# A change to a kernel

A Trainium2 kernel in raw Bass. Each change is traced through the code before it is run; then its result is given, and at the end why.

## The inputs

From the reference program:

~~~python
kernel_name = 'mk_flamingo_gated_d2_seqx_r8_1d5e99'
~~~

The reference program's inputs, by name, type and shape:

~~~text
x: float32 [64, 64, 128]
ctx_1024: float32 [64, 64, 128]
mask_BxS2_bk0: bool [64, 64]
g_xattn: float32 [2]
g_ffn: float32 [2]
L0_xattn_ln_x_g: float32 [128]
L0_xattn_ln_x_b: float32 [128]
L0_xattn_ln_l_g: float32 [128]
L0_xattn_ln_l_b: float32 [128]
L0_xattn_q_gamma: float32 [64]
L0_xattn_k_gamma: float32 [64]
L0_xattn_W_q: float32 [128, 128]
L0_xattn_W_kv: float32 [128, 256]
L0_xattn_W_out: float32 [128, 128]
L0_xattn_b_out: float32 [128]
L0_ffn_norm_g: float32 [128]
L0_ffn_norm_b: float32 [128]
L0_ffn_slot_g: float32 [128]
L0_ffn_slot_b: float32 [128]
L0_ffn_scale: float32 [1]
L0_ffn_slot_embeds: float32 [16, 64, 128]
L0_ffn_Wg: float32 [16, 128, 256]
L0_ffn_bg: float32 [16, 256]
L0_ffn_Wu: float32 [16, 128, 256]
L0_ffn_bu: float32 [16, 256]
L0_ffn_Wd: float32 [16, 256, 128]
L0_ffn_bd: float32 [16, 128]
L1_xattn_gamma_media: float32 [128]
L1_xattn_beta_media: float32 [128]
L1_xattn_gamma_lat: float32 [128]
L1_xattn_beta_lat: float32 [128]
L1_xattn_Wq: float32 [128, 1024]
L1_xattn_bq: float32 [1024]
L1_xattn_Wkv: float32 [128, 2048]
L1_xattn_bkv: float32 [2048]
L1_xattn_Wo: float32 [1024, 128]
L1_xattn_bo: float32 [128]
L1_ffn_router_w: float32 [8, 128]
L1_ffn_w_gate: float32 [8, 256, 128]
L1_ffn_w_up: float32 [8, 256, 128]
L1_ffn_w_down: float32 [8, 128, 256]
~~~

## The kernel

This version passes the check below. Parts that the changes do not touch are left out, as marked.

~~~python
from contextlib import ExitStack
import concourse.bass as bass
from concourse import mybir
F32 = mybir.dt.float32
F32R = mybir.dt.float32r
U8 = mybir.dt.uint8
U32 = mybir.dt.uint32
ALU = mybir.AluOpType
ACT = mybir.ActivationFunctionType
AX = mybir.AxisListType
P = 128
BATCHES = 64
SEQ = 64
D = 128
PAIRS = BATCHES // 2
OB = 8
OP = OB // 2
OT = OB * SEQ
OCTETS = BATCHES // OB
# ... lines 20 to 22 left out
def need(eng, sem, count):
    if isinstance(count, int) and count <= 0:
        return
    eng.wait_ge(sem, count)
# ... lines 27 to 34 left out
def has_core(o):
    return not (isinstance(o, int) and o < 0)
def has_head(o):
    return not (isinstance(o, int) and o >= OCTETS - 1)
def column(vector):
    return vector.rearrange("(d a) -> d a", a=1)
def all_rows(vector):
    return vector.partition_broadcast(P)
def over(ap, n, at):
    ap = ap.unsqueeze(at)
# ... lines 45 to 50 stand in the diff
        sb = self.sb(keep)
        self.x = sb("x", [P, PAIRS, D])
        self.bn = sb("x_bn", [P, PAIRS, 6])
        self.stats = sb("x_stats", [P, PAIRS, 2])
        self.inv = sb("x_inv", [P, PAIRS])
        self.cstats = sb("ctx_stats", [P, PAIRS, 2])
        self.cinv = sb("ctx_inv", [P, PAIRS])
        self.ident = sb("ident", [P, P])
        self.gates = sb("gates", [P, 4])
        self.stored = keep.enter_context(nc.semaphore("out_stored"))
    def sb(self, ctx):
        def make(name, shape, dt=F32):
            return ctx.enter_context(self.nc.sbuf_tensor(name, shape, dt))
        return make
    def bank(self, ctx, name, shape=None, banks=1):
        shape = shape or [P, 512 * banks]
        return ctx.enter_context(self.nc.psum_tensor(name, shape, F32))
# ... lines 68 to 77 left out
def product3(pe, out, stationary, moving, start=True, stop=True, **more):
    pe.matmul(out, stationary[0], moving[0], start=start, stop=False, **more)
    pe.matmul(out, stationary[0], moving[1], start=False, stop=False, **more)
    return pe.matmul(out, stationary[1], moving[0], start=False, stop=stop, **more)
def tokens(ap):
    return ap.rearrange("(p b) n d -> (b n) p d", b=2)
def stage_start(c):
    nc, ins = c.nc, c.ins
    with ExitStack() as ctx:
        sb, sem = c.sb(ctx), c.sem(ctx)
# ... lines 88 to 92 left out
        def _(sp):
# ... lines 94 to 96 left out
            for g in range(4):
                src = ins["g_ffn" if g % 2 else "g_xattn"][g // 2:g // 2 + 1]
                sp.dma_start(graw[:, g:g + 1], src.partition_broadcast(P)).then_inc(gate_loaded, 16)
        @block.gpsimd
        def _(pool):
            pool.memset(c.ident[:], 0.0).then_inc(zeroed, 1)
# ... lines 103 to 115 left out
def stage_attention0(c):
    nc, ins = c.nc, c.ins
    HEADS, DH = 2, 64
    with ExitStack() as ctx:
        sb, sem = c.sb(ctx), c.sem(ctx)
# ... lines 121 to 131 left out
        bias = sb("mask_bias", [P, BATCHES * SEQ], F32R)
        ones = sb("ones_row0", [P, P], F32R)
        xh, ch = sb("x_hat0", [P, OP, D]), sb("ctx_hat0", [P, OP, D])
# ... lines 135 to 148 left out
        fresh = sb("x_fresh0", [P, OP, D])
        bn = sb("bn_a", [P, OP, 6])
        X, K = c.bank(ctx, "psX", [P, OB, P], 2), c.bank(ctx, "psK", [P, OB // 2, 2 * D], 2)
        S, T = c.bank(ctx, "psS", [P, OB, P], 2), c.bank(ctx, "psT", [P, OB, P], 2)
# ... lines 153 to 156 left out
        s = {n: sem("a_" + n) for n in names.split()}
# ... lines 158 to 206 left out
        def _(dve):
# ... lines 208 to 221 left out
            def finish(o):
                need(dve, s["out_proj"], o + 1)
                need(dve, s["x_biased"], o + 1)
                xo = c.x[:, bass.ds(4 * o, OP), :]
                dve.scalar_tensor_tensor(fresh[:], T[:, 0:OP, :], c.gates[:, 0:1], xo, ALU.mult, ALU.add
                                         ).then_inc(s["x_new"], 1)
                keep_fresh(c, dve, o, fresh, bn, s["x_new"], s["bn"])
# ... lines 229 to 290 left out
        def _(act):
# ... lines 292 to 297 left out
            def body(o, par):
                h = o + 1
                if has_head(o):
# ... lines 301 to 303 left out
                    act.activation(kvin[:, :, SEQ:P], X[:, OP:OB, :].rearrange("p t (b n) -> p (t b) n", b=2),
                                   ACT.Identity, bias=cols[:, 3:4], scale=cols[:, 2:3]).then_inc(s["kv_in"], 1)
                    act.activation(lat[:], X[:, OP:OB, :], ACT.Identity, bias=cols[:, 3:4], scale=cols[:, 2:3]
                                   ).then_inc(s["kv_in"], 1)
                    act.activation(kvin[:, :, 0:SEQ], X[:, 0:OP, :].rearrange("p t (b n) -> p (t b) n", b=2),
                                   ACT.Identity, bias=cols[:, 1:2], scale=cols[:, 0:1]).then_inc(s["kv_in"], 1)
                if has_core(o):
                    for g in range(2):
                        r = half_of(g)
                        need(act, s["shifted"], 2 * o + g + 1)
                        act.activation(pr[:, r, :], pr[:, r, :], ACT.Exp).then_inc(s["exped"], 1)
                if has_head(o):
# ... lines 316 to 319 left out
                    act.copy(kv[1 - par][:, 0:OB // 2, :], K[:]).then_inc(s["kv_copied"], 1)
# ... lines 321 to 323 left out
                    act.copy(q[:], X[:, 0:OP, :]).then_inc(s["q_copied"], 1)
                if has_head(o):
                    need(act, s["kv_proj"], 2 * h + 2)
                    act.copy(kv[1 - par][:, OB // 2:OB, :], K[:]).then_inc(s["kv_copied"], 1)
                if has_core(o):
                    need(act, s["pt"], o + 1)
                    need(act, s["av"], o)
                    for g in range(2):
                        act.copy(pT[:, half_of(g), :], T[:, half_of(g), :]).then_inc(s["probsT"], 1)
# ... lines 333 to 337 left out
                if has_core(o):
# ... lines 339 to 341 left out
                    act.copy(oT[DH:P, :, :], S[DH:P, :, SEQ:P]).then_inc(s["oT_ready"], 1)
                if has_head(o):
                    need(act, s["kt"], h + 1)
                    need(act, s["sim"], 2 * (h - 1))
                    act.activation(kT[1 - par][:], X[:], ACT.Identity, scale=gam[:, 1:2]).then_inc(s["kT_ready"], 1)
# ... lines 347 to 356 left out
        def _(pe):
            pe.wait_ge(s["wq_loaded"], 48)
            def body(o, par):
                h = o + 1
                if has_head(o):
# ... lines 362 to 368 left out
                    last.then_inc(s["tx"], 1)
                if has_core(o):
                    need(pe, s["kT_ready"], o + 1)
                    need(pe, s["qT_ready"], o + 1)
                    if isinstance(o, int) and o == 0:
                        pe.wait_ge(s["ones_ready"], 3)
# ... lines 375 to 414 left out
                if has_head(o):
# ... lines 416 to 422 left out
                    for p in range(OP):
                        last = pe.transpose(K[:, p // 2, (p % 2) * D:(p % 2 + 1) * D], qn[:, p, :], c.ident[:])
                    last.then_inc(s["qt"], 1)
            walk(pe, body)
def stage_experts0(c):
    nc, ins = c.nc, c.ins
    E, F = 16, 2 * P
# ... lines 430 to 444 stand in the diff
        bcol = sb("b_cols", [P, 2, EH])
        ng, nb = sb("norm_g", [P, D]), sb("norm_b", [P, D])
# ... lines 447 to 461 stand in the diff
        eo = [sb(f"expert_out{i}", [P, OP, D]) for i in range(2)]
        fresh, bn = sb("x_fresh1", [P, OP, D]), sb("bn_b", [P, OP, 6])
        G = [c.bank(ctx, f"psG{i}") for i in range(2)]
        U = [c.bank(ctx, f"psU{i}") for i in range(2)]
        OUT, DN = c.bank(ctx, "psOut", [P, OP, D]), c.bank(ctx, "psDown", [P, OP, D])
# ... lines 467 to 477 stand in the diff
        work = gel[0][:, 0:2 * PAIRS].rearrange("p (a t) -> p a t", a=2)
        sbn = gel[1][:, 0:6 * CH].rearrange("p (t n) -> p t n", n=6)
        se_raw = hid[0][:].rearrange("p a (b d) -> p (a b) d", d=D)
        se_hat = hid[1][:].rearrange("p a (b d) -> p (a b) d", d=D)
# ... lines 482 to 487 stand in the diff
                         .rearrange("(c p) d -> p c d", p=P)).then_inc(s["slots_loaded"], 16)
            for n, name in enumerate(("slot_g", "slot_b")):
                sp.dma_start(slot_cols[:, n:n + 1], column(ins["L0_ffn_" + name])).then_inc(s["vecs_loaded"], 16)
            sp.dma_start(slot_cols[:, 2:3], all_rows(ins["L0_ffn_scale"])).then_inc(s["vecs_loaded"], 16)
            sp.dma_start(ng[:], all_rows(ins["L0_ffn_norm_g"])).then_inc(s["vecs_loaded"], 16)
            sp.dma_start(nb[:], all_rows(ins["L0_ffn_norm_b"])).then_inc(s["vecs_loaded"], 16)
            for n, name in enumerate(("bg", "bu")):
                sp.dma_start(b_rows[:, n, :], ins["L0_ffn_" + name].rearrange("e (h f) -> (e h) f", h=2)
                             ).then_inc(s["rows_loaded"], 16)
            sp.dma_start(wg_raw[:], ins["L0_ffn_Wg"].rearrange("e d f -> d e f")).then_inc(s["wg_loaded"], 16)
            sp.dma_start(wu_raw[:], ins["L0_ffn_Wu"].rearrange("e d f -> d e f")).then_inc(s["wu_loaded"], 16)
            sp.dma_start(wd[:], ins["L0_ffn_Wd"].rearrange("e (h f) o -> f e h o", h=2)).then_inc(s["wd_loaded"], 16)
            for e in range(2):
                sp.dma_start(bd[e * SEQ:(e + 1) * SEQ, :, :],
                             ins["L0_ffn_bd"].rearrange("(c e) d -> e c d", e=2)[e].partition_broadcast(SEQ)
# ... lines 503 to 514 stand in the diff
                        need(pool, s["tx"], o)
                        t = xn[1 - par]
# ... lines 517 to 524 stand in the diff
        @block.vector
        def _(dve):
            x_stats(c, dve, s["aggr"])
            dve.wait_ge(s["slots_loaded"], 16)
            for t in range(CH):
                dve.bn_stats(sbn[:, t, :], se_raw[:, t, :]).then_inc(s["slot_bn"], 1)
            for t in range(CH):
                dve.wait_ge(s["slot_bn"], t + 1)
                dve.bn_aggr(sst[:, t, :], sbn[:, t, :]).then_inc(s["slot_aggr"], 1)
            dve.wait_ge(s["slot_aggr"], CH)
            norm_scales(dve, work, [(c.stats, True), (sst, False)], s["inv_a"])
            dve.wait_ge(s["inv_b"], 2)
            dve.reciprocal(c.inv[:], work[:, 0, 0:PAIRS]).then_inc(s["inv_done"], 1)
            dve.reciprocal(sinv[:], work[:, 1, 0:CH]).then_inc(s["inv_done"], 1)
            dve.wait_ge(s["inv_done"], 2)
            for t in range(CH):
                dve.tensor_scalar(se_hat[:, t, :], se_raw[:, t, :], sst[:, t, 0:1], sinv[:, t:t + 1],
                                  ALU.subtract, ALU.mult).then_inc(s["slot_hat"], 1)
            dve.wait_ge(s["b_t"], 1)
            dve.tensor_copy(bcol[:], DN[:, 0, 0:2 * EH]).then_inc(s["b_ready"], 1)
# ... lines 545 to 553 stand in the diff
                q = 4 * k + 2 * e + half
                need(dve, s["up"], q + 1)
                need(dve, s["gelu"], q + 1)
                need(dve, s["down"], 2 * k)
                dve.scalar_tensor_tensor(hid[e][:, half, :], U[half][:], bcol[:, 1, 4 * ch + 2 * e + half:][:, 0:1],
                                         gel[half][:], ALU.add, ALU.mult).then_inc(s["hidden"], 1)
            def expert_out(k, g, ch):
                need(dve, s["down"], 2 * k + g + 1)
# ... lines 562 to 594 stand in the diff
                            t = 4 * (o + 1) + p
# ... lines 596 to 604 stand in the diff
                        need(dve, s["up"], 4 * k)
                        for b in range(2):
                            hi, lo = (sl[i][n][:].rearrange("p e (t b) n -> p e t b n", b=2)[:, :, :, b, :] for n in (0, 1))
# ... lines 608 to 643 stand in the diff
                act.wait_ge(s["inv_a"], n + 1)
                act.activation(work[:, n, 0:wide], work[:, n, 0:wide], ACT.Sqrt).then_inc(s["inv_b"], 1)
            act.wait_ge(s["slot_gb"], 1)
            act.wait_ge(s["slot_tx"], 1)
            act.activation(se_T, M[:].rearrange("p a n -> p (a n)"), ACT.Identity, bias=slot_gb[:, 1:2],
                           scale=slot_gb[:, 0:1]).then_inc(s["slot_T"], 1)
# ... lines 650 to 658 stand in the diff
                q = 4 * k + 2 * e + half
                need(act, s["gate"], q + 1)
# ... lines 661 to 685 stand in the diff
                        need(act, s["sl_lo"], k)
                        for b in range(2):
# ... lines 688 to 708 stand in the diff
            pe.wait_ge(s["rows_loaded"], 32)
            for n in range(2):
                last = pe.transpose(DN[:, 0, n * EH:(n + 1) * EH], b_rows[:, n, :], c.ident[0:EH, 0:EH])
            last.then_inc(s["b_t"], 1)
            pe.wait_ge(s["slot_hat"], CH)
            for t in range(CH):
                last = pe.transpose(M[:, t // OP, (t % OP) * P:(t % OP + 1) * P], se_hat[:, t, :], c.ident[:])
            last.then_inc(s["slot_tx"], 1)
            pe.wait_ge(s["slot_lo"], 1)
# ... lines 718 to 723 stand in the diff
                need(pe, s["sl_lo"], k + 1)
                x = [sl[ch % 2][n][:, e, :, :].rearrange("p b n -> p (b n)") for n in (0, 1)]
                cols = slice(half * P, (half + 1) * P)
                need(pe, s["gelu"], q - 1)
                product3(pe, G[half][:], [w[:, 2 * ch + e, cols] for w in wg], x).then_inc(s["gate"], 1)
                need(pe, s["hidden"], q - 1)
                product3(pe, U[half][:], [w[:, 2 * ch + e, cols] for w in wu], x).then_inc(s["up"], 1)
            def down(k, g, ch):
                need(pe, s["eo_ready"], 2 * k + g)
                for half in range(2):
                    need(pe, s["hidden"], 4 * k + 3 + half)
                    for j in range(OP):
                        b = OP * g + j
                        for e in range(2):
                            last = pe.matmul(DN[e * SEQ:(e + 1) * SEQ, j, :], hid[e][:, half, b * SEQ:(b + 1) * SEQ],
                                             wd[:, 2 * ch + e, half, :], start=(half == 0 and j == 0), stop=(half == 1),
                                             skip_group_check=True)
                last.then_inc(s["down"], 1)
            def combine(k, g, ch, o=None):
                need(pe, s["eo_ready"], 2 * k + g + 1)
                if g == 0:
                    need(pe, s["ct_ready"], k + 1)
                first = ch == 0 and g == 0
                if first:
# ... lines 748 to 780 stand in the diff
                        need(pe, s["sl_lo"], k + 1)
                        e = eb[i][:].rearrange("p (t b) n -> p t (b n)", b=2)
# ... lines 783 to 836 stand in the diff
    H = 8
    HP = H // 2
    SCALE = float(D) ** -0.5
    with ExitStack() as ctx:
        sb, sem = c.sb(ctx), c.sem(ctx)
# ... lines 842 to 845 left out
        a = [sb(f"A_{n}", [P, H, D], F32R) for n in ("hi", "lo")]
# ... lines 847 to 854 left out
        xh, ch = sb("x_hat2", [P, OP, D]), sb("ctx_hat2", [P, OP, D])
        kvT = [sb(f"kv_inT{i}", [P, OB, P]) for i in range(2)]
        kvN = [sb(f"kv_in2_{i}", [P, OB, D]) for i in range(2)]
        lat = [sb(f"latents_{n}", [P, OB, SEQ], F32R) for n in ("hi", "lo")]
# ... lines 859 to 863 left out
        fresh, bn = sb("x_fresh2", [P, D]), sb("bn_c", [P, 6])
        S = [c.bank(ctx, f"psS{i}", [P, HP, P]) for i in range(2)]
        X = c.bank(ctx, "psX2", [P, OB, P], 2)
        Q, T = c.bank(ctx, "psQ"), c.bank(ctx, "psT2", [P, HP, P])
        Y, O = c.bank(ctx, "psY"), c.bank(ctx, "psO2")
        WX = [(X[:, 0:HP, :], X[:, HP:H, :]), (S[0][:], S[1][:]), (T[:], Q[:].rearrange("p (h d) -> p h d", h=HP))]
# ... lines 870 to 876 left out
        def exists(o, j, back):
            return not isinstance(o, int) or 0 <= OB * o + j - back < BATCHES
# ... lines 879 to 890 left out
        def _(sp):
            sp.dma_start(b_rows[:, 0, :], ins["L1_xattn_bq"].rearrange("(h d) -> h d", h=H)).then_inc(s["rows_loaded"], 16)
            sp.dma_start(b_rows[:, 1, :], ins["L1_xattn_bkv"][H * D:2 * H * D].rearrange("(h d) -> h d", h=H)
                         ).then_inc(s["rows_loaded"], 16)
# ... lines 895 to 904 left out
        def _(pool):
            pool.wait_ge(s["b_ready"], 1)
            pool.tensor_copy(bv_all[:], over(b_cols[:, 1, :], P, 2)).then_inc(s["bv_ready"], 1)
            pool.wait_ge(s["bo_ready"], 1)
            pool.tensor_scalar(gbo[:], bo[:], c.gates[:, 2:3], None, ALU.mult).then_inc(s["gbo_ready"], 1)
            pool.wait_ge(s["gbo_ready"], 1)
            def slot(o, par, j):
                n = o * OB + j
                if exists(o, j, 1):
                    need(pool, s["row_inv"], n)
                    p = pr[(j - 1) % 4]
                    pool.tensor_tensor(p[:], p[:], over(rs[:], P, 2), ALU.mult).then_inc(s["normed"], 1)
                if j == 0 and has_head(o):
                    need(pool, s["x_hat"], o + 2)
                    xo = c.x[:, bass.ds(4 * (o + 1), OP), :]
                    pool.tensor_tensor(xo, xo, over(gbo[:], OP, 1), ALU.add).then_inc(s["x_biased"], 1)
# ... lines 921 to 928 left out
        def _(dve):
# ... lines 930 to 932 left out
            dve.reciprocal(c.inv[:], work[:, 0, :]).then_inc(s["inv_done"], 1)
            dve.wait_ge(s["inv_done"], 1)
            def hats(h):
# ... lines 936 to 940 left out
                last.then_inc(s["x_hat"], 1)
# ... lines 942 to 956 left out
            dve.tensor_copy(a_raw[:], X[:]).then_inc(s["a_raw"], 1)
            dve.wait_ge(s["cq_prod"], 1)
            dve.tensor_scalar(cq[:], Y[:, 0:H], SCALE, None, ALU.mult).then_inc(s["cq_ready"], 1)
            dve.wait_ge(s["a_hi"], 1)
            dve.tensor_tensor(a[1][:], a_raw[:], a[0][:].bitcast(F32), ALU.subtract).then_inc(s["a_lo"], 1)
# ... lines 962 to 974 left out
                    dve.tensor_tensor(pr[j % 4][:], S[j % 2][:], over(nmax[j % 2][:], P, 2), ALU.add).then_inc(s["shifted"], 1)
# ... lines 976 to 995 left out
        def _(act):
# ... lines 997 to 1002 left out
            def q_out(o, par, h):
# ... lines 1004 to 1006 left out
                act.activation(qT[1 - par][:, :, h, :], Q[:].rearrange("p (b n) -> p b n", b=OB), ACT.Identity,
                               bias=cq[:, h:h + 1], scale=SCALE).then_inc(s["q_ready"], 1)
# ... lines 1009 to 1043 left out
        def _(pe):
# ... lines 1045 to 1049 left out
            for w in range(3):
                for h in range(H):
                    src = wq[:, h, :] if w == 0 else wkv[:, (w - 1) * H + h, :]
# ... lines 1053 to 1132 left out
def stage_experts1(c):
    nc, ins = c.nc, c.ins
    E, HALVES = 8, 2
    WB = E * HALVES // OP
    TAKEN = -3e38
    with ExitStack() as ctx:
        sb, sem = c.sb(ctx), c.sem(ctx)
        raw = [sb(f"w_{n}_raw1", [P, E * HALVES, P]) for n in ("gate", "up", "down")]
        wgu = [[sb(f"w_{n}T_{m}1", [P, E * HALVES, P], F32R) for m in ("hi", "lo")] for n in ("gate", "up")]
        wd = sb("w_downT1", [P, E * HALVES, D])
        r_raw = sb("router_raw", [E, D])
        rw = [sb(f"routerT_{m}", [P, E], F32R) for m in ("hi", "lo")]
        work = sb("inv_work3", [P, 1, PAIRS])
        xh = [sb(f"x_hat3_{i}", [P, OP, D]) for i in range(2)]
        lnT = [sb(f"x_normedT3_{m}", [P, OCTETS, OT], F32R) for m in ("hi", "lo")]
# ... lines 1148 to 1151 left out
        top, first = sb("top", [P, 2, PAIRS]), sb("first", [P, PAIRS])
# ... lines 1153 to 1156 left out
        G = [c.bank(ctx, f"psG3_{i}") for i in range(2)]
        U = [c.bank(ctx, f"psU3_{i}") for i in range(2)]
# ... lines 1159 to 1161 left out
        WX = [G[0], U[0], G[1], U[1]]
# ... lines 1163 to 1191 left out
        def _(dve):
# ... lines 1193 to 1199 left out
            def x_hat(o):
# ... lines 1201 to 1258 left out
            def add(o, e):
# ... lines 1260 to 1282 left out
        def _(act):
# ... lines 1284 to 1296 left out
            for k in range(3 * WB):
                act.wait_ge(s["wt"], k + 1)
                r = slice(k % WB * OP, (k % WB + 1) * OP)
                src = WX[k % 4][:].rearrange("p (a b) -> p a b", b=P)
# ... lines 1301 to 1317 left out
        def _(pe):
# ... lines 1319 to 1360 left out
            def down(o, e):
                q = E * o + e
                need(pe, s["hidden"], 2 * (q + 1))
                if isinstance(o, int) and q < 2:
                    pe.wait_ge(s["copied"], 1)
                need(pe, s["added"], q - 1)
                for t in range(OP):
                    for half in range(HALVES):
                        last = pe.matmul(Y[e % 2][:, t, :], hid[e % 2][:, half, t * P:(t + 1) * P],
                                         wd[:, HALVES * e + half, :], start=(half == 0), stop=(half == 1))
                last.then_inc(s["down"], 1)
# ... lines 1372 to 1388 left out
def keep_fresh(c, dve, o, fresh, bn, made, bn_done):
    need(dve, made, o + 1)
    for p in range(OP):
        dve.bn_stats(bn[:, p, :], fresh[:, p, :]).then_inc(bn_done, 1)
    dve.tensor_scalar(c.x[:, bass.ds(4 * o, OP), :], fresh[:], 1.0, None, ALU.mult)
    need(dve, bn_done, 4 * o + 4)
    dve.tensor_scalar(c.bn[:, bass.ds(4 * o, OP), :], bn[:], 1.0, None, ALU.mult)
# ... lines 1396 to 1408 left out
def kernel(**inputs):
# ... lines 1410 to 1414 left out
    for name, value in inputs.items():
        a = np.ascontiguousarray(value)
        arrays[f"in_{name}"] = a
        ins[name] = nc.dram_tensor(f"in_{name}", a.shape, mybir.dt.from_np(a.dtype), kind="ExternalInput").ap()
# ... lines 1419 to 1422 left out
~~~

## The check

Each version is built for the chip and then run in the instruction-level simulator with its race detector on. The run must end, and the outputs must be finite and agree with the reference within bounds. A version can fail by a data race, a semaphore race, a deadlock, NaN or inf, wrong values, a read of memory that it has not written, or a refusal by the build. The simulator fills memory that was never written with NaN and refuses most reads of bytes that still belong to an earlier tile.

## Change 1, to the kernel above

~~~diff
--- before.py
+++ after.py
@@ -45,6 +45,8 @@
     shape = list(ap.shape)
     shape[at] = n
     return ap.to_broadcast(shape)
+def lined_up(nc):
+    return (nc.sbuf_base + 31) // 32 * 32
 class Chip:
     def __init__(self, nc, ins, out, keep):
         self.nc, self.ins, self.out, self.keep = nc, ins, out, keep
@@ -430,15 +432,17 @@
     CH = E // 2
     EH = 2 * E
     LAST = CH * OCTETS - 1
+    EARLY = ((), (), (), (), (2,), (), (5,), (7,))
+    LATE = ((), (), (0,), (1,), (3,), (4,), (6,), ())
     with ExitStack() as ctx:
         sb, sem = c.sb(ctx), c.sem(ctx)
-        def pair(n):
-            at = (nc.sbuf_base + 31) // 32 * 32
-            return sb(n + "_raw", [P, E, F]), nc.alloc_sbuf_tensor_at(n + "_lo", [P, E, F], F32R, offset=at)
-        wg_raw, a_ = pair("w_gate")
-        wu_raw, b_ = pair("w_up")
-        wg = [sb("w_gate_hi", [P, E, F], F32R)[:], a_[:]]
-        wu = [sb("w_up_hi", [P, E, F], F32R)[:], b_[:]]
+        wg_hi, wu_hi = sb("w_gate_hi", [P, E, F], F32R), sb("w_up_hi", [P, E, F], F32R)
+        wg_at = lined_up(nc)
+        wg_raw = sb("w_gate_raw", [P, E, F])
+        wu_at = lined_up(nc)
+        wu_raw = sb("w_up_raw", [P, E, F])
+        wg = [wg_hi, nc.alloc_sbuf_tensor_at("w_gate_lo", [P, E, F], F32R, offset=wg_at)]
+        wu = [wu_hi, nc.alloc_sbuf_tensor_at("w_up_lo", [P, E, F], F32R, offset=wu_at)]
         wd = sb("w_down", [P, E, 2, D])
         seT = [sb(f"slotsT_{n}", [P, E * SEQ], F32R) for n in ("hi", "lo")]
         bd = sb("b_down", [P, CH, D])
@@ -447,15 +451,20 @@
         slot_cols = sb("slot_cols", [P, 3])
         slot_gb = sb("slot_gb", [P, 2])
         sst, sinv = sb("slot_stats", [P, CH, 2]), sb("slot_inv", [P, CH])
+        ones = sb("ones_col", [P, 1])
         xh = sb("x_hat1", [P, OP, D])
         xn = [sb(f"x_normed1_{i}", [P, OP, D]) for i in range(2)]
-        lnT = [[sb(f"x_normedT_{n}{i}", [P, OT], F32R) for n in ("hi", "lo")] for i in range(2)]
-        ca = [sb(f"combine{i}", [P, OP, E * SEQ]) for i in range(2)]
-        na, ra = sb("neg_max_c", [P, OP]), [sb(f"combine_inv{i}", [P, OP]) for i in range(2)]
+        lnT = [sb(f"x_normedT_{n}", [P, OT], F32R) for n in ("hi", "lo")]
+        raw = sb("logits0", [P, CH, OT])
+        nm = sb("neg_max_d", [P, CH, OB])
+        top = sb("top_over_chunks", [P, OT])
+        mtok, mb = sb("max_c", [P, OP]), sb("max_c_row", [P, OT])
         eb = [sb(f"dispatchT{i}", [P, OB, SEQ]) for i in range(2)]
-        nm, rb = sb("neg_max_d", [P, OB]), sb("dispatch_inv", [P, OB])
+        rb = sb("dispatch_inv", [P, OB])
         dn = sb("dispatch", [P, OP, P])
-        ct = [sb(f"combineT{i}", [P, OP, P]) for i in range(2)]
+        ct = [sb(f"combineT{i}", [P, OP, P]) for i in range(4)]
+        total = sb("combine_sum", [P, OP, P])
+        ra = sb("combine_inv", [P, OP])
         sl = [[sb(f"slots_{n}{i}", [P, 2, OB, SEQ], F32R) for n in ("hi", "lo")] for i in range(2)]
         gel = [sb(f"gelu{i}", [P, OT]) for i in range(2)]
         hid = [sb(f"hidden{i}", [P, 2, OT]) for i in range(2)]
@@ -467,11 +476,12 @@
         M = c.bank(ctx, "psM", [P, 2, 512], 2)
         M0 = M[:, 0, :]
         M1 = M[:, 1, :].rearrange("p (t s) -> p t s", t=OP)
-        names = ("wg_loaded wu_loaded wd_loaded slots_loaded vecs_loaded rows_loaded split_hi split_lo "
+        G0 = G[0][:].rearrange("p (t s) -> p t s", t=OP)
+        names = ("wg_loaded wu_loaded wd_loaded slots_loaded vecs_loaded rows_loaded split_hi split_lo ones_ready "
                  "aggr inv_a inv_b inv_done slot_bn slot_aggr slot_gb slot_hat slot_tx slot_T slot_hi slot_lo b_t b_ready "
-                 "x_hat x_scaled x_normed tx lnT_hi lnT_lo la la_max la_exp la_inv la_gated lb lb_max lb_shifted lb_exp "
-                 "lb_sum lb_inv eb_normed td d_ready ct_t ct_ready sl sl_hi sl_lo gate up gelu hidden down eo_ready "
-                 "combined x_new bn")
+                 "x_hat x_scaled x_normed tx lnT_hi lnT_lo lb lb_max raw top_t mtok mb mb_ready "
+                 "shifted eb_exp eb_sum eb_inv eb_normed td d_ready sl sl_hi sl_lo ct_sub ct_ready ct_summed "
+                 "den den_inv den_gated gate up gelu hidden down eo_ready combined x_new bn")
         s = {n: sem("b_" + n) for n in names.split()}
         block = ctx.enter_context(nc.Block())
         b_rows = eo[0][0:EH, 0:2, :]
@@ -482,6 +492,8 @@
         se_T = hid[0][:].rearrange("p a n -> p (a n)")
         def exists(o, ch, ahead):
             return not isinstance(o, int) or 0 <= CH * o + ch + ahead <= LAST
+        def score_bank(o, n):
+            return M0 if has_core(o) else (M0, M[:, 1, :], G[0][:], G[1][:])[n % 4]
         @block.sync
         def _(sp):
             sp.dma_start(se_raw, ins["L0_ffn_slot_embeds"].rearrange("e s d -> (e s) d")
@@ -503,12 +515,35 @@
                              ).then_inc(s["wd_loaded"], 16)
         @block.gpsimd
         def _(pool):
+            pool.memset(ones[:], 1.0).then_inc(s["ones_ready"], 1)
             pool.wait_ge(s["vecs_loaded"], 16 * 5)
             pool.tensor_scalar(slot_gb[:], slot_cols[:, 0:2], slot_cols[:, 2:3], None, ALU.mult
                                ).then_inc(s["slot_gb"], 1)
+            def shift_combine(o, ch):
+                k = o * CH + ch
+                need(pool, s["mb_ready"], o + 1)
+                need(pool, s["raw"], k + 1)
+                need(pool, s["combined"], 2 * (k - 3))
+                need(pool, s["ct_summed"], k - 3)
+                pool.tensor_tensor(ct[ch % 4][:].rearrange("p t n -> p (t n)"), raw[:, ch, :], mb[:], ALU.subtract
+                                   ).then_inc(s["ct_sub"], 1)
+            def sum_combine(o, ch):
+                k = o * CH + ch
+                need(pool, s["ct_ready"], k + 1)
+                if ch == 0:
+                    need(pool, s["den"], o)
+                    pool.tensor_copy(total[:], ct[ch % 4][:]).then_inc(s["ct_summed"], 1)
+                else:
+                    need(pool, s["ct_summed"], k)
+                    pool.tensor_tensor(total[:], total[:], ct[ch % 4][:], ALU.add).then_inc(s["ct_summed"], 1)
             def body(o, par):
                 for ch in range(CH):
                     k = o * CH + ch
+                    if has_core(o):
+                        if ch == 0:
+                            shift_combine(o, 0)
+                        if ch < CH - 1:
+                            shift_combine(o, ch + 1)
                     if ch == 0 and has_head(o):
                         need(pool, s["x_hat"], o + 2)
                         need(pool, s["sl"], 8 * o)
@@ -517,8 +552,13 @@
                         pool.tensor_tensor(t[:], xh[:], over(ng[:], OP, 1), ALU.mult).then_inc(s["x_scaled"], 1)
                         need(pool, s["x_scaled"], o + 2)
                         pool.tensor_tensor(t[:], t[:], over(nb[:], OP, 1), ALU.add).then_inc(s["x_normed"], 1)
+                    if has_core(o):
+                        if ch == 0:
+                            sum_combine(o, 0)
+                        if ch < CH - 1:
+                            sum_combine(o, ch + 1)
                     if exists(o, ch, 2):
-                        need(pool, s["lb_inv"], k + 3)
+                        need(pool, s["eb_inv"], k + 3)
                         e = eb[ch % 2]
                         pool.tensor_tensor(e[:], e[:], over(rb[:], SEQ, 2), ALU.mult).then_inc(s["eb_normed"], 1)
             walk(pool, body)
@@ -545,9 +585,9 @@
             dve.wait_ge(s["slot_hi"], 1)
             dve.tensor_tensor(seT[1][:], se_T, seT[0][:].bitcast(F32), ALU.subtract).then_inc(s["slot_lo"], 1)
             dve.wait_ge(s["split_hi"], 1)
-            dve.tensor_tensor(wg[1], wg_raw[:], wg[0].bitcast(F32), ALU.subtract).then_inc(s["split_lo"], 1)
+            dve.tensor_tensor(wg[1][:], wg_raw[:], wg[0][:].bitcast(F32), ALU.subtract).then_inc(s["split_lo"], 1)
             dve.wait_ge(s["split_hi"], 2)
-            dve.tensor_tensor(wu[1], wu_raw[:], wu[0].bitcast(F32), ALU.subtract).then_inc(s["split_lo"], 1)
+            dve.tensor_tensor(wu[1][:], wu_raw[:], wu[0][:].bitcast(F32), ALU.subtract).then_inc(s["split_lo"], 1)
             dve.wait_ge(s["split_lo"], 2)
             dve.wait_ge(s["wd_loaded"], 48)
             def hidden(k, e, ch, half):
@@ -562,33 +602,31 @@
                 need(dve, s["combined"], 2 * k + g - 1)
                 dve.tensor_tensor(eo[g][:], DN[:], over(bd[:, ch, :], OP, 1), ALU.add
                                   ).then_inc(s["eo_ready"], 1)
-            def finish(o, par):
+            def column_max(o, n):
+                j = 8 * (o + 1) + n
+                need(dve, s["lb"], j + 1)
+                if n == 1:
+                    need(dve, s["top_t"], o + 1)
+                    need(dve, s["raw"], j)
+                if n > 0:
+                    need(dve, s["lb_max"], j)
+                    dve.tensor_tensor(top[:], raw[:, 0, :] if n == 1 else top[:], score_bank(o, n), ALU.max)
+                dve.tensor_reduce(nm[:, n, :], score_bank(o, n).rearrange("p (b n) -> p b n", b=OB), AX.X, ALU.max,
+                                  negate=True).then_inc(s["lb_max"], 1)
+            def finish(o):
                 need(dve, s["combined"], 2 * CH * (o + 1))
                 need(dve, s["x_normed"], o + 1)
+                need(dve, s["den_gated"], o + 1)
                 for p in range(OP):
-                    last = dve.scalar_tensor_tensor(fresh[:, p, :], OUT[:, p, :], ra[par][:, p:p + 1],
+                    last = dve.scalar_tensor_tensor(fresh[:, p, :], OUT[:, p, :], ra[:, p:p + 1],
                                                     c.x[:, 4 * o + p, :], ALU.mult, ALU.add)
                 last.then_inc(s["x_new"], 1)
-                keep_fresh(c, dve, o, fresh, bn, s["x_new"], s["bn"])
             def body(o, par):
                 for ch in range(CH):
                     k = o * CH + ch
-                    if has_core(o):
-                        hidden(k, 0, ch, 0)
-                        if exists(o, ch, -1):
-                            expert_out(k - 1, 1, (ch - 1) % CH)
-                    if exists(o, ch, 2):
-                        e = eb[ch % 2]
-                        need(dve, s["lb"], k + 3)
-                        scores = M0.rearrange("p (b n) -> p b n", b=OB)
-                        dve.tensor_reduce(nm[:], scores, AX.X, ALU.max, negate=True).then_inc(s["lb_max"], 1)
-                        need(dve, s["lb_max"], k + 3)
-                        need(dve, s["td"], k + 1)
-                        dve.tensor_tensor(e[:], scores, over(nm[:], SEQ, 2), ALU.add).then_inc(s["lb_shifted"], 1)
-                    if has_core(o):
-                        hidden(k, 0, ch, 1)
-                        if ch == 0 and not (isinstance(o, int) and o == 0):
-                            finish(o - 1, 1 - par)
+                    done = ch == 0 and not (isinstance(o, int) and o <= 0)
+                    if has_core(o) and exists(o, ch, -1):
+                        expert_out(k - 1, 1, (ch - 1) % CH)
                     if ch == 0 and has_head(o):
                         need(dve, s["x_normed"], o + 1)
                         for p in range(OP):
@@ -596,9 +634,50 @@
                             last = dve.tensor_scalar(xh[:, p, :], c.x[:, t, :], c.stats[:, t, 0:1],
                                                      c.inv[:, bass.ds(t, 1)], ALU.subtract, ALU.mult)
                         last.then_inc(s["x_hat"], 1)
+                    if has_head(o):
+                        for n in EARLY[ch]:
+                            column_max(o, n)
+                    if has_core(o):
+                        hidden(k, 0, ch, 0)
+                        hidden(k, 0, ch, 1)
+                    if exists(o, ch, 2):
+                        n = (ch + 2) % CH
+                        need(dve, s["raw"], k + 3)
+                        need(dve, s["lb_max"], k + 3)
+                        need(dve, s["td"], k + 1)
+                        dve.tensor_tensor(eb[ch % 2][:], raw[:, n, :].rearrange("p (b n) -> p b n", b=OB),
+                                          over(nm[:, n, :], SEQ, 2), ALU.add).then_inc(s["shifted"], 1)
                     if has_core(o):
                         hidden(k, 1, ch, 0)
                         hidden(k, 1, ch, 1)
+                    if has_head(o):
+                        for n in LATE[ch]:
+                            column_max(o, n)
+                        if ch == 1:
+                            need(dve, s["lnT_hi"], o + 2)
+                            need(dve, s["lb"], 8 * (o + 1))
+                            dve.tensor_tensor(lnT[1][:], G[0][:], lnT[0][:].bitcast(F32), ALU.subtract
+                                              ).then_inc(s["lnT_lo"], 1)
+                        if ch == CH - 1:
+                            need(dve, s["top_t"], o + 2)
+                            need(dve, s["mb"], o + 1)
+                            dve.tensor_reduce(mtok[:], G0, AX.X, ALU.max).then_inc(s["mtok"], 1)
+                    if done:
+                        finish(o - 1)
+                    if has_core(o):
+                        expert_out(k, 0, ch)
+                    if has_core(o) and ch == CH - 1:
+                        need(dve, s["den"], o + 1)
+                        need(dve, s["x_new"], o)
+                        dve.reciprocal(ra[:], U[0][:, 0:OP]).then_inc(s["den_inv"], 1)
+                        need(dve, s["den_inv"], o + 1)
+                        dve.tensor_scalar(ra[:], ra[:], c.gates[:, 1:2], None, ALU.mult).then_inc(s["den_gated"], 1)
+                    if exists(o, ch, 2):
+                        need(dve, s["eb_exp"], k + 3)
+                        need(dve, s["eb_normed"], k + 2)
+                        dve.tensor_reduce(rb[:], eb[ch % 2][:], AX.X, ALU.add).then_inc(s["eb_sum"], 1)
+                        need(dve, s["eb_sum"], k + 3)
+                        dve.reciprocal(rb[:], rb[:]).then_inc(s["eb_inv"], 1)
                     if exists(o, ch, 1):
                         i = (ch + 1) % 2
                         need(dve, s["sl_hi"], k + 2)
@@ -608,36 +687,12 @@
                             last = dve.tensor_tensor(
                                 lo, M[:, b, :].rearrange("p (t e n) -> p e t n", t=OP, e=2), hi.bitcast(F32), ALU.subtract)
                         last.then_inc(s["sl_lo"], 1)
-                    if has_core(o):
-                        expert_out(k, 0, ch)
-                    if ch == 1 and has_head(o):
-                        need(dve, s["lnT_hi"], o + 2)
-                        need(dve, s["la"], 4 * o)
-                        need(dve, s["lb"], 8 * o)
-                        t = lnT[1 - par]
-                        dve.tensor_tensor(t[1][:], M0, t[0][:].bitcast(F32), ALU.subtract).then_inc(s["lnT_lo"], 1)
-                    if 2 <= ch < 2 + OP and has_head(o):
-                        p = ch - 2
-                        need(dve, s["la"], 4 * (o + 1) + p + 1)
-                        need(dve, s["la_exp"], 4 * (o + 1) + p)
-                        dve.tensor_reduce(na[:, p:p + 1], M[:].rearrange("p a n -> p (a n)"), AX.X, ALU.max, negate=True
-                                          ).then_inc(s["la_max"], 1)
-                        if p == OP - 1:
-                            need(dve, s["la_exp"], 4 * (o + 2))
-                            r = ra[1 - par]
-                            dve.reciprocal(r[:], r[:]).then_inc(s["la_inv"], 1)
-                            need(dve, s["la_inv"], o + 2)
-                            dve.tensor_scalar(r[:], r[:], c.gates[:, 1:2], None, ALU.mult).then_inc(s["la_gated"], 1)
-                    if exists(o, ch, 2):
-                        e = eb[ch % 2]
-                        need(dve, s["lb_exp"], k + 3)
-                        need(dve, s["eb_normed"], k + 2)
-                        dve.tensor_reduce(rb[:], e[:], AX.X, ALU.add).then_inc(s["lb_sum"], 1)
-                        need(dve, s["lb_sum"], k + 3)
-                        dve.reciprocal(rb[:], rb[:]).then_inc(s["lb_inv"], 1)
+                    if done:
+                        keep_fresh(c, dve, o - 1, fresh, bn, s["x_new"], s["bn"])
             walk(dve, body)
             expert_out(LAST, 1, CH - 1)
-            finish(OCTETS - 1, 1)
+            finish(OCTETS - 1)
+            keep_fresh(c, dve, OCTETS - 1, fresh, bn, s["x_new"], s["bn"])
         @block.scalar
         def _(act):
             for n, wide in enumerate((PAIRS, CH)):
@@ -650,9 +705,9 @@
             act.wait_ge(s["slot_T"], 1)
             act.copy(seT[0][:], se_T).then_inc(s["slot_hi"], 1)
             act.wait_ge(s["wg_loaded"], 16)
-            act.copy(wg[0], wg_raw[:]).then_inc(s["split_hi"], 1)
+            act.copy(wg[0][:], wg_raw[:]).then_inc(s["split_hi"], 1)
             act.wait_ge(s["wu_loaded"], 16)
-            act.copy(wu[0], wu_raw[:]).then_inc(s["split_hi"], 1)
+            act.copy(wu[0][:], wu_raw[:]).then_inc(s["split_hi"], 1)
             act.wait_ge(s["b_ready"], 1)
             act.wait_ge(s["split_lo"], 2)
             def gelu(k, e, ch, half):
@@ -661,25 +716,46 @@
                 need(act, s["hidden"], q - 1)
                 act.activation(gel[half][:], G[half][:], ACT.Gelu, bias=bcol[:, 0, 4 * ch + 2 * e + half:][:, 0:1]
                                ).then_inc(s["gelu"], 1)
+            def keep_raw(o, n):
+                j = 8 * (o + 1) + n
+                need(act, s["lb"], j + 1)
+                need(act, s["shifted"], j - 7)
+                need(act, s["ct_sub"], j - 7)
+                act.copy(raw[:, n, :], score_bank(o, n)).then_inc(s["raw"], 1)
+            def exp_combine(o, ch):
+                k = o * CH + ch
+                need(act, s["ct_sub"], k + 1)
+                act.activation(ct[ch % 4][:], ct[ch % 4][:], ACT.Exp).then_inc(s["ct_ready"], 1)
             def body(o, par):
                 for ch in range(CH):
                     k = o * CH + ch
                     i = (ch + 1) % 2
+                    if has_head(o):
+                        for n in EARLY[ch]:
+                            keep_raw(o, n)
                     if has_core(o):
-                        gelu(k, 0, ch, 0)
-                        gelu(k, 0, ch, 1)
+                        for e in range(2):
+                            for half in range(2):
+                                gelu(k, e, ch, half)
+                    if has_head(o):
+                        for n in LATE[ch]:
+                            keep_raw(o, n)
                     if exists(o, ch, 1):
                         need(act, s["td"], k + 2)
                         need(act, s["sl"], k + 1)
                         act.copy(dn[:], M1).then_inc(s["d_ready"], 1)
+                    if ch == 1 and has_head(o):
+                        need(act, s["tx"], o + 2)
+                        need(act, s["lb"], 8 * (o + 1))
+                        act.copy(lnT[0][:], G[0][:]).then_inc(s["lnT_hi"], 1)
+                    if exists(o, ch, 2):
+                        need(act, s["shifted"], k + 3)
+                        act.activation(eb[ch % 2][:], eb[ch % 2][:], ACT.Exp).then_inc(s["eb_exp"], 1)
                     if has_core(o):
-                        gelu(k, 1, ch, 0)
-                    if exists(o, ch, 1):
-                        need(act, s["ct_t"], k + 2)
-                        need(act, s["combined"], 2 * k)
-                        act.copy(ct[i][:], M1).then_inc(s["ct_ready"], 1)
-                    if has_core(o):
-                        gelu(k, 1, ch, 1)
+                        if ch == 0:
+                            exp_combine(o, 0)
+                        if ch < CH - 1:
+                            exp_combine(o, ch + 1)
                     if exists(o, ch, 1):
                         need(act, s["sl"], k + 2)
                         need(act, s["up"], 4 * k)
@@ -688,21 +764,10 @@
                             hi = sl[i][0][:].rearrange("p e (t b) n -> p e t b n", b=2)[:, :, :, b, :]
                             last = act.copy(hi, M[:, b, :].rearrange("p (t e n) -> p e t n", t=OP, e=2))
                         last.then_inc(s["sl_hi"], 1)
-                    if ch == 1 and has_head(o):
-                        need(act, s["tx"], o + 2)
-                        need(act, s["la"], 4 * o)
-                        need(act, s["lb"], 8 * o)
-                        act.copy(lnT[1 - par][0][:], M0).then_inc(s["lnT_hi"], 1)
-                    if exists(o, ch, 2):
-                        need(act, s["lb_shifted"], k + 3)
-                        act.activation(eb[ch % 2][:], eb[ch % 2][:], ACT.Exp).then_inc(s["lb_exp"], 1)
-                    if 2 <= ch < 2 + OP and has_head(o):
-                        p = ch - 2
-                        need(act, s["la_max"], 4 * (o + 1) + p + 1)
-                        need(act, s["ct_t"], 8 * o)
-                        need(act, s["x_new"], o)
-                        act.activation(ca[1 - par][:, p, :], M[:].rearrange("p a n -> p (a n)"), ACT.Exp,
-                                       bias=na[:, p:p + 1], accum_out=ra[1 - par][:, p:p + 1]).then_inc(s["la_exp"], 1)
+                    if ch == CH - 1 and has_head(o):
+                        need(act, s["mb"], o + 2)
+                        need(act, s["ct_sub"], 8 * (o + 1))
+                        act.copy(mb[:], G[1][:]).then_inc(s["mb_ready"], 1)
             walk(act, body)
         @block.tensor
         def _(pe):
@@ -718,6 +783,16 @@
             pe.wait_ge(s["b_ready"], 1)
             pe.wait_ge(s["split_lo"], 2)
             pe.wait_ge(s["wd_loaded"], 48)
+            pe.wait_ge(s["ones_ready"], 1)
+            def scores(o, n):
+                j = 8 * (o + 1) + n
+                need(pe, s["lnT_hi"], o + 2)
+                need(pe, s["lnT_lo"], o + 2)
+                back = 1 if has_core(o) else 4
+                need(pe, s["raw"], j + 1 - back)
+                need(pe, s["lb_max"], j + 1 - back)
+                product3(pe, score_bank(o, n), [w[:, n * P:(n + 1) * P] for w in seT], [w[:] for w in lnT]
+                         ).then_inc(s["lb"], 1)
             def gate_up(k, e, ch, half):
                 q = 4 * k + 2 * e + half
                 need(pe, s["sl_hi"], k + 1)
@@ -748,33 +823,34 @@
                     need(pe, s["x_new"], o)
                 for j in range(OP):
                     t, r = 2 * g + j // 2, slice(j % 2 * SEQ, (j % 2 + 1) * SEQ)
-                    last = pe.matmul(OUT[r, t, :], ct[ch % 2][:, t, r], eo[g][:, j, :], start=first and j < 2,
+                    last = pe.matmul(OUT[r, t, :], ct[ch % 4][:, t, r], eo[g][:, j, :], start=first and j < 2,
                                      stop=(ch == CH - 1), skip_group_check=True)
                 last.then_inc(s["combined"], 1)
             def body(o, par):
                 for ch in range(CH):
                     k = o * CH + ch
                     i = (ch + 1) % 2
+                    if has_head(o):
+                        for n in EARLY[ch]:
+                            need(pe, s["sl_hi"], k + 1)
+                            need(pe, s["sl_lo"], k + 1)
+                            scores(o, n)
                     if has_core(o):
-                        gate_up(k, 0, ch, 0)
-                        if exists(o, ch, -1):
-                            down(k - 1, 1, (ch - 1) % CH)
-                            combine(k - 1, 0, (ch - 1) % CH, o)
-                    if exists(o, ch, 2):
-                        need(pe, s["sl_hi"], k + 1)
-                        need(pe, s["sl_lo"], k + 1)
+                        if ch == 0:
+                            need(pe, s["mtok"], o + 1)
+                            need(pe, s["mb_ready"], o + 1)
+                            need(pe, s["den_inv"], o)
                         if ch == 2 and has_head(o):
                             need(pe, s["lnT_hi"], o + 2)
                             need(pe, s["lnT_lo"], o + 2)
-                        if 3 <= ch <= 6 and has_head(o):
-                            need(pe, s["la_exp"], 4 * (o + 1) + ch - 2)
-                        need(pe, s["lb_shifted"], k + 2)
-                        c2 = (ch + 2) % CH
-                        ln = lnT[par if ch < CH - 2 else 1 - par]
-                        product3(pe, M0, [w[:, c2 * P:(c2 + 1) * P] for w in seT], [w[:] for w in ln]
-                                 ).then_inc(s["lb"], 1)
-                    if has_core(o):
-                        gate_up(k, 0, ch, 1)
+                        for e in range(2):
+                            for half in range(2):
+                                gate_up(k, e, ch, half)
+                    if has_head(o):
+                        for n in LATE[ch]:
+                            scores(o, n)
+                    if has_core(o) and exists(o, ch, -1):
+                        combine(k - 1, 1, (ch - 1) % CH)
                     if exists(o, ch, 1):
                         need(pe, s["eb_normed"], k + 2)
                         need(pe, s["sl_hi"], k + 1)
@@ -783,54 +859,49 @@
                         for t in range(OP):
                             last = pe.transpose(M1[:, t, :], e[:, t, :], c.ident[:])
                         last.then_inc(s["td"], 1)
+                    if ch == 1 and has_head(o):
+                        need(pe, s["x_normed"], o + 2)
+                        need(pe, s["gelu"], 4 * k + 3)
+                        for t in range(OP):
+                            last = pe.transpose(G0[:, t, :], xn[1 - par][:, t, :], c.ident[:])
+                        last.then_inc(s["tx"], 1)
+                    if ch == CH - 1 and has_head(o):
+                        need(pe, s["lb_max"], 8 * (o + 2))
+                        need(pe, s["gelu"], 4 * k + 3)
+                        for t in range(OP):
+                            last = pe.transpose(G0[:, t, :], top[:, t * P:(t + 1) * P], c.ident[:])
+                        last.then_inc(s["top_t"], 1)
+                    if ch == CH - 1 and has_core(o):
+                        need(pe, s["ct_summed"], 8 * (o + 1))
+                        need(pe, s["hidden"], 4 * k + 3)
+                        for t in range(OP):
+                            last = pe.matmul(U[0][:, t:t + 1], total[:, t, :], ones[:], start=True, stop=True)
+                        last.then_inc(s["den"], 1)
                     if has_core(o):
-                        if exists(o, ch, -1):
-                            combine(k - 1, 1, (ch - 1) % CH)
-                        gate_up(k, 1, ch, 0)
+                        down(k, 0, ch)
                     if exists(o, ch, 1):
                         need(pe, s["d_ready"], k + 2)
-                        src = ca[par if ch < CH - 1 else 1 - par]
-                        c1 = (ch + 1) % CH
-                        if c1 == 0:
-                            need(pe, s["la_exp"], 4 * (o + 2))
-                        for t in range(OP):
-                            last = pe.transpose(M1[:, t, :], src[:, t, c1 * P:(c1 + 1) * P], c.ident[:])
-                        last.then_inc(s["ct_t"], 1)
-                    if has_core(o):
-                        gate_up(k, 1, ch, 1)
-                    if exists(o, ch, 1):
-                        need(pe, s["ct_ready"], k + 2)
-                        if exists(o, ch, 2):
-                            need(pe, s["lb_shifted"], k + 3)
+                        if has_head(o):
+                            n = 8 * (o + 1) + max(sum(EARLY[:ch + 1] + LATE[:ch + 1], ()), default=-1) + 1
+                            need(pe, s["raw"], n)
+                            need(pe, s["lb_max"], n)
                         src = xn[par if ch < CH - 1 else 1 - par]
                         for b in range(OB):
                             r = slice((b % 2) * SEQ, (b % 2 + 1) * SEQ)
                             last = pe.matmul(M[:, b % 2, (b // 2) * P:(b // 2 + 1) * P], src[r, b // 2, :],
                                              dn[r, b // 2, :], start=True, stop=True)
                         last.then_inc(s["sl"], 1)
+                    if ch == CH - 1 and has_head(o):
+                        need(pe, s["mtok"], o + 2)
+                        need(pe, s["gelu"], 4 * k + 4)
+                        for t in range(OP):
+                            last = pe.matmul(G[1][:, t * P:(t + 1) * P], mtok[:, t:t + 1].to_broadcast([P, P]), c.ident[:],
+                                             start=True, stop=True)
+                        last.then_inc(s["mb"], 1)
                     if has_core(o):
-                        down(k, 0, ch)
-                    if ch == 1 and has_head(o):
-                        need(pe, s["x_normed"], o + 2)
-                        need(pe, s["sl_hi"], k + 2)
-                        need(pe, s["sl_lo"], k + 2)
-                        for t in range(OP):
-                            last = pe.transpose(M[:, 0, t * P:(t + 1) * P], xn[1 - par][:, t, :], c.ident[:])
-                        last.then_inc(s["tx"], 1)
-                    if 2 <= ch < 2 + OP and has_head(o):
-                        p = ch - 2
-                        need(pe, s["sl_hi"], k + 2)
-                        need(pe, s["sl_lo"], k + 2)
-                        need(pe, s["lnT_hi"], o + 2)
-                        need(pe, s["lnT_lo"], o + 2)
-                        need(pe, s["la_exp"], 4 * (o + 1) + p)
-                        for half in range(2):
-                            last = product3(pe, M[:, half, :], [w[:, p * P:(p + 1) * P] for w in lnT[1 - par]],
-                                            [w[:, half * 512:(half + 1) * 512] for w in seT])
-                        last.then_inc(s["la"], 1)
+                        down(k, 1, ch)
+                        combine(k, 0, ch, o)
             walk(pe, body)
-            down(LAST, 1, CH - 1)
-            combine(LAST, 0, CH - 1)
             combine(LAST, 1, CH - 1)
 def stage_attention1(c):
     nc, ins = c.nc, c.ins
~~~

### Trace

1. Hunks in order.
 - `lined_up`; the weight hi/raw/lo tensors are allocated in another order, lo still over raw.
 - SBUF: one `lnT` pair instead of two; `ca` and `na` go; `raw`, `top`, `mtok`, `mb`, `total`, `ones` and four `ct` come.
 - `G0` views bank G[0]; semaphore names change; `score_bank` is M0 with a core, else M0, M[:,1], G[0], G[1] by `n % 4`.
 - Pool: `shift_combine`, `sum_combine`. DVE: `column_max`, `mtok`, denominator, split `finish`. ACT: `keep_raw`, `exp_combine`, `mb` copy. PE: `scores`, `tx` and `top_t` in G[0], `mb` in G[1], `den` in U[0], reordered `down` and `combine`.

2. Space and aliases. Leaving: `ca` 32 KiB and one `lnT` pair 4 KiB. Arriving: `raw` 16, `ct` +4, `top` 2, `mb` 2, `total` 2 KiB and small tiles. The stage shrinks. `wg_at` is taken just before `w_gate_raw`, so lo overlays raw exactly; the elementwise subtract over its own input existed before.

3. Arithmetic. `scores` gives slots by 512 tokens. `top` is the maximum over chunks, its transpose is tokens by slots, and `mtok` is [P,4]. `matmul(G[1].., mtok broadcast, ident)` gives out[m, tok] = mtok[tok], a row maximum on every partition. `ct = exp(raw - mb)` keeps slots on partitions, as `combine` expects. `total.T @ ones` is the sum over all 1024 slots per token. Operands are fp32 or, for `scores`, float32r from SBUF, outputs go to PSUM, and Pool touches only SBUF. The values hold.

4. Chunk order. EARLY and LATE give ch2:0, ch3:1, ch4:2,3, ch5:4, ch6:5,6, ch7:7. At ch6 the `shifted` for chunk 8(o+1)+0 needs `raw` 8(o+1)+1, filled at ch2. Can `keep_raw` overwrite a live chunk? `need(act, s["shifted"], j - 7)` and `ct_sub` at `j - 7` cover chunk j-8. `nm[:, 7]` is rewritten at ch7 and last used at ch5, on the same queue. No live value is lost.

5. `ct` slots. Chunk k reuses the slot of k-4; `combined` 2(k-3) and `ct_summed` k-3 are exactly its last readers. `total` is refilled after `den` o; `mb` waits for `ct_sub` 8(o+1); `mtok` waits for the previous `mb` matmul.

6. Prologue o=-1. Could `top_t` overwrite G[0] before ACT has read chunk 6? Its own wait is `lb_max` 8. PE first issues td for chunk 0, needing `eb_normed` 1, which needs `eb_inv` 1 and `eb_exp` 1; ACT issues that exp after `keep_raw(6)` on its FIFO queue. So the read of G[0] is ordered. For G[1], `sl` waits for `raw` 8 before `mb`. td into M[:,1] is covered by the same chain for chunk 5.

7. Steady banks. `tx` in G[0] waits for `gelu` 4k+3, meaning index 4k+2 has been read; at ch2 PE waits for `lnT_hi` and `lnT_lo` before the next gate. At ch0 PE waits for `mtok`, `mb_ready` and `den_inv`, protecting G[0], G[1], U[0]. `den` waits for `hidden` 4k+3, the last reader of U[0]. M0 is rewritten by `sl` only after `raw` and `lb_max` reach n; for ch4 that is 8(o+1)+4.

8. Deadlock, middle trip, ch4. PE score 2 needs `raw` and `lb_max` from ch3; ACT and DVE handle it before their gelu and hidden work, matching PE. Then gates, score 3, `combine(k-1,1)` with `eo_ready` 2k from DVE's first instruction. td needs `eb_normed` k+2 from the previous trip. `down(k,0)` feeds `expert_out(k,0)`; `sl` needs `d_ready`, issued after the gelus; `down(k,1)` needs `eo_ready` 2k+1. No cycle.

9. Deadlock at ch7 and ch0. `column_max(7)` precedes the hiddens, so `top_t` proceeds, then DVE's `mtok`, PE's `sl` and `mb`, ACT's `mb_ready`. `den` needs `ct_summed` 8(o+1), which Pool makes at ch6. At ch0 `shift_combine(o,0)` needs `mb_ready` o+1 from the earlier trip; ACT's `exp_combine(o,0)` follows; PE's `combine(k,0)` needs `x_new` o from `finish`, whose `combined` 16·o PE issued earlier. At the tail, `expert_out(LAST,1)` has `down` 128 from the body and PE's last combine follows. The waits can all be met.

10. Two readers of one score bank. PE increments `lb` once per score. ACT: `need(act, s["lb"], j + 1)` then `act.copy(raw[:, n, :], score_bank(o, n))`. DVE: `need(dve, s["lb"], j + 1)` then `tensor_reduce` of `score_bank(o, n)`, for n>0 preceded by `tensor_tensor(top...)` on that bank. Does something order these two? `keep_raw` waits besides on `shifted` and `ct_sub` of the older chunk j-8, never on `lb_max` j+1. `column_max` waits on `raw` only when n == 1, at count j, which is chunk 0's copy, not its own.

11. Real numbers. At o=-1, n=0: `lb` reaches 1; ACT's `shifted` and `ct_sub` counts are -7 and skipped; DVE has no more waits. ACT copies all 128 partitions of M0 while DVE reduces the same 128 partitions of M0. In the loop, n=2 repeats this at the start of ch4. The PSUM page of the Trainium skill states that ScalarE and VectorE on one bank and quadrant at once is a collision, reads against reads included. The removed code kept them apart: `lb` scores were read by DVE only, and the `la` exp waited for `la_max`. Other printed double reads are chained, such as `lnT_hi` before `lnT_lo` and `sl_hi` before `sl_lo`.

12. Same-queue data. `top` from chunk n-1 is read after `lb_max` j, incremented by the reduce issued after that write. `ra` is scaled after `den_inv`. Each new count has one incrementing engine, so no semaphore race is found.

13. Weighing. Values, space, reuse and progress hold on the printed lines. The unordered ACT and DVE reads of one score bank occur from the first score, with both released by the same increment. This is a PSUM bank conflict; the remaining doubt is whether two overlapping reads are counted by the detector. The forecast is a failure there.

Verdict before the run: it fails with a data race (chance of passing: 46 in 100).

### Result

The version failed with a data race.

~~~text
PsumBankConflict: PSUM bank conflict (core 0): Activation READ(psM) and the earlier DVE READ(psM) both use PSUM bank 6, partitions 0-31, and nothing orders them: the earlier instruction is DVE instruction #466 and engine Activation is only synchronized with DVE instructions through #465.
Prior Instruction I-2066 : DVE TensorReduce wait:S[b_lb]>=1 out=[dt.float32@neg_max_d_set:[[64, 128], [1, 8]]] in=[dt.float32@psM_set:[[1024, 128], [64, 8], [1, 64]]] op=AluOpType.max axis=AxisListType.X negate=True  update:S[b_lb_max]++1
Current Instruction I-4038 : ACT TensorCopy wait:S[b_lb]>=1 out=[dt.float32@logits0_set:[[4096, 128], [1, 512]]] in=[dt.float32@psM_set:[[1024, 128], [1, 512]]]  update:S[b_raw]++1
~~~

## Trying a fix

Steps 10 and 11 found this. DVE #466, the `neg_max_d` reduce, and the ACT copy to `logits0` both wait for `b_lb` >= 1 and read `psM` bank 6. The repair makes `column_max` await its own copy, `raw` j + 1, covering both its reads.

~~~diff
--- before.py
+++ after.py
@@ -608,5 +608,5 @@
                 if n == 1:
                     need(dve, s["top_t"], o + 1)
-                    need(dve, s["raw"], j)
+                need(dve, s["raw"], j + 1)
                 if n > 0:
                     need(dve, s["lb_max"], j)
~~~

Every DVE read of a score bank now follows the ACT copy of that score, and `lb_max` then implies `raw`, so PE's rewrites stay ordered. The new risk is a cycle: `keep_raw` waits only for `lb` and the older chunk's `shifted` and `ct_sub`, all issued earlier, in EARLY and LATE places alike. Further `raw` increments come in order from ACT. A second fault hidden behind the first remains the main doubt. Chance of passing: 82 in 100.

The patched version passed the check.

The pass confirms that the added wait closes the race with no deadlock in the check; the patched version was not run on a chip. It cures the fault: both DVE reads of a score bank now follow the ACT copy. It gives up only the overlap of the two engines on one score, which the bank rule forbids. The `lb` wait left in `column_max` is now implied by `raw` j + 1. No other place to mend shows.

## Why change 1 failed

Two engines that touch one PSUM bank and quadrant at once collide, reads against reads included. The rule comes from the message and from the PSUM page of the Trainium skill. That page measured wrong data and status 1004, so on a chip the results would be at risk when the two reads overlap.

The kernel before the change had DVE alone read the `lb` scores, and its `la` exp waited for `la_max`.

The trace in hindsight. The forecast was right. Steps 10 and 11 decided it, and the skipped ACT counts of -7 recount correctly. Step 8 names one source wrongly: at ch4 of a middle trip, `eb_normed` k+2 comes from Pool's work at ch3 of the same trip, not from the previous trip. The count is still made earlier, so its conclusion about progress does not change.

The result settles the doubt in step 13: the detector does count two reads of one bank. The failing run alone did not show the values of step 3 or the progress of steps 8 and 9. The patched version ends with correct outputs and differs only in the `raw` wait of `column_max`, which supports these steps, in the simulator only. The trace named no second fault, and none appeared.

To carry over. When a change adds a second engine that accesses a PSUM bank and quadrant, check that the accesses of the two engines are ordered, directly or through other waits. That both readers wait for the producer's count does not order them, and two reads that overlap in time already collide.
